# A change to a kernel

A Trainium2 kernel in raw Bass. Each change is traced through the code before it is run; then its result is given, and at the end why.

## The inputs

From the reference program:

~~~python
kernel_name = 'mk_gnn_resnorm_d4_gnn_r8_d4e65b'
~~~

The reference program's inputs, by name, type and shape:

~~~text
x: float32 [12500, 32]
src: int32 [400000]
dst: int32 [400000]
edge_attr_3: float32 [400000, 3]
edge_attr_32: float32 [400000, 32]
edge_weight: float32 [400000]
L0_gnn_mu: float32 [32, 3]
L0_gnn_sigma: float32 [32, 3]
L0_gnn_W: float32 [32, 32]
L0_gnn_b: float32 [32]
L1_gnn_w1: float32 [1, 64]
L1_gnn_b1: float32 [64]
L1_gnn_w2: float32 [64, 384]
L1_gnn_b2: float32 [384]
L2_gnn_W1: float32 [96, 64]
L2_gnn_b1: float32 [64]
L2_gnn_W2: float32 [64, 32]
L2_gnn_b2: float32 [32]
~~~

## The kernel

This version passes the check below. Parts that the changes do not touch are left out, as marked.

~~~python
import math
from contextlib import ExitStack, contextmanager
import numpy as np
import concourse.bass as bass
from concourse import mybir
F32 = mybir.dt.float32
F16 = mybir.dt.float16
BF16 = mybir.dt.bfloat16
I32 = mybir.dt.int32
FP8 = mybir.dt.float8e4
U8 = mybir.dt.uint8
U16 = mybir.dt.uint16
# ... lines 13 to 15 left out
N, E, F = 12500, 400000, 32
P = 128
NB = 98
NP = NB * P
G = 196
T = 16
GE = T * P
EP = G * GE
ST = 4
CH = T // ST
SW = CH * P
SL = EP // ST
DEEP = 4
# ... lines 29 to 112 left out
def bc(ap, axis, n):
    a = ap.unsqueeze(axis)
    shape = list(a.shape)
    shape[axis] = n
    return a.broadcast_to(shape)
# ... lines 118 to 123 left out
def gnn_kernel(nc, a, out):
# ... lines 125 to 129 left out
    def S(name):
        if name not in sems:
            keep = name.startswith(lasting)
            sems[name] = spare.pop() if spare and not keep else ctx.enter_context(nc.semaphore(f"{name}_{next(serial)}"))
        return sems[name]
# ... lines 135 to 141 left out
    def sb(stack, name, shape, dt=F32):
        made[0] += 1
        return stack.enter_context(nc.sbuf_tensor(f"{name}_{made[0]}", shape, dt))
    def ps(stack, name, shape, dt=F32):
        made[0] += 1
        return stack.enter_context(nc.psum_tensor(f"{name}_{made[0]}", shape, dt))
# ... lines 148 to 161 left out
    d_tab = dram("d_tab", (NP, F))
# ... lines 163 to 180 left out
    with ctx:
# ... lines 182 to 331 left out
        with ExitStack() as st, nc.Block() as block:
# ... lines 333 to 367 left out
            before = sb(st, "before", [NB, P])
# ... lines 369 to 402 left out
            def _(e):
# ... lines 404 to 472 left out
                e.tensor_tensor(below[:, :, :], part[:, :, :], bc(nodes[:, :], 2, FB), ALU.is_le).then_inc(S("vc"), 1)
# ... lines 474 to 510 left out
                for to, of in ((endi, st2), (starti, st3)):
# ... lines 512 to 526 left out
                    e.tensor_scalar(to[:, :], rc[:, :], -SW, 2, ALU.bitwise_and, ALU.logical_shift_left).then_inc(S("vc"), 1)
                    e.tensor_scalar(rb[:, :], rc[:, :], P - 1, 4, ALU.bitwise_and, ALU.logical_shift_left).then_inc(S("vc"), 1)
                    e.tensor_scalar(rc[:, :], rc[:, :], SW - P, 5, ALU.bitwise_and, ALU.arith_shift_right).then_inc(S("vc"), 1)
# ... lines 530 to 626 left out
        def scatter_starts(e, of=slice(0, NB)):
# ... lines 628 to 634 left out
        with ExitStack() as st:
# ... lines 636 to 651 left out
            with nc.Block() as block:
# ... lines 653 to 773 left out
                def _(e):
                    e.sem_inc(S("fpk"), 2)
                    for b in range(NSB):
# ... lines 777 to 780 left out
                        e.activation(keys[:, :, :, b], pk[b % 2][:, :, :], ACT.Copy).then_inc(S("kc"), 1)
# ... lines 782 to 797 left out
        def head_buffers(st, part, share=None):
# ... lines 799 to 941 left out
        def count_out(e, A, c, u):
# ... lines 943 to 952 left out
            e.activation(A["stage"][h][:, :, WN // 4 * v:WN // 4 * (v + 1)],
                         A["pw"][w % 2][:, 0:KW].rearrange("p (h d) -> p h d", d=WN // 4), ACT.Copy).then_inc(S("n_ev"), 1)
# ... lines 955 to 992 left out
        def layer_norm(e, of=slice(0, NB)):
# ... lines 994 to 999 left out
            e.tensor_tensor(T1[:, of, :], T1[:, of, :], bc(st1[:, of], 2, F), ALU.subtract).then_inc(S("vc"), 1)
# ... lines 1001 to 1017 left out
            e.tensor_tensor(XN[:, of, :], T1[:, of, :], bc(st3[:, of], 2, F), ALU.mult).then_inc(S("vc"), 1)
            e.wait_ge(S("vc"), 1)
            e.sem_inc(S("vc"), -1)
        def ln_sqrt(e, of=slice(0, NB)):
# ... lines 1022 to 1035 left out
            e.sem_inc(S("is"), -16)
# ... lines 1037 to 1047 left out
        def scan_buffers(st, deep, own=True, wide=1):
            b = {}
            b["row"] = [sb(st, f"row{n}", [P, wide * SW]) for n in range(deep)]
            b["sc"] = [sb(st, f"sc{k}", [P, SW]) for k in range(2)]
            b["so"] = [sb(st, f"so{k}", [P, T, F]) for k in range(2)]
            if own:
                b["pb"] = [ps(st, f"pb{k}", [P, T, F]) for k in range(2)]
            return b
        def scan_dve(e, b, n, src, op0, op1, wide=1):
            k, d, w = n % 2, n // wide, n % wide
            e.wait_ge(S("tp"), 1)
            e.sem_inc(S("tp"), -1)
            if w == 0:
                e.wait_ge(S(f"row{d}"), 64)
                e.sem_inc(S(f"row{d}"), -64)
            e.wait_ge(S(f"fsc{k}"), 1)
            e.sem_inc(S(f"fsc{k}"), -1)
            e.wait_ge(S("carry"), 1)
            e.sem_inc(S("carry"), -1)
            e.tensor_tensor_scan(b["sc"][k][:, :], b["row"][d][:, w * SW:(w + 1) * SW], src, b["sc"][1 - k][:, SW - 1:SW],
                                 op0, op1).then_inc(S("sc"), 1)
        def scan_back(e, b, n, wide=1):
            k = n % 2
            e.wait_ge(S("sc"), 1)
            e.sem_inc(S("sc"), -1)
# ... lines 1073 to 1076 left out
            e.wait_ge(S(f"fpb{h}"), 1)
            e.sem_inc(S(f"fpb{h}"), -1)
            for j in range(CH):
                last = e.transpose(b["pb"][h][:, j * ST:(j + 1) * ST, :], b["sc"][k][:, j * P:(j + 1) * P], ident[:, :])
            last.then_inc(S(f"pb{h}"), 1)
        def scan_store(e, b, s, k):
            h = k % len(b["pb"])
            e.wait_ge(S(f"pb{h}"), 1)
            e.sem_inc(S(f"pb{h}"), -1)
# ... lines 1086 to 1088 left out
            e.activation(b["so"][k][:, :, :], b["pb"][h][:, :, :], ACT.Copy).then_inc(S("so"), 1)
            e.wait_ge(S("so"), 1)
            e.sem_inc(S("so"), -1)
            e.sem_inc(S(f"fpb{h}"), 1)
            e.dma_start(scan_v[bass.ds(s, 1), :, :, :].rearrange("a p t f -> (a p) t f"), b["so"][k][:, :, :]
                        ).then_inc(S(f"st{k}"), 16)
        def scan_start(b, first):
            def dve(e):
                e.memset(b["sc"][1][:, SW - 1:SW], first).then_inc(S("vc"), 1)
# ... lines 1098 to 1102 left out
            def pe(e):
                for k in range(len(b["pb"])):
                    e.sem_inc(S(f"fpb{k}"), 1)
# ... lines 1106 to 1112 left out
        def scan_finish(b):
# ... lines 1114 to 1119 left out
            def pe(e):
                for k in range(len(b["pb"])):
                    e.wait_ge(S(f"fpb{k}"), 1)
                    e.sem_inc(S(f"fpb{k}"), -1)
# ... lines 1124 to 1135 left out
        def add_tails(e, tails, of=slice(0, NB)):
# ... lines 1137 to 1145 left out
        with ExitStack() as st:
# ... lines 1147 to 1149 left out
            sc = [sb(st, f"sc{k}", [P, SW]) for k in range(2)]
# ... lines 1151 to 1180 left out
            tp = ps(edges, "tp", [P, SW])
# ... lines 1182 to 1186 left out
            pb = tp[:, :].rearrange("p (t f) -> p t f", f=F)
            count_psum(edges, A)
            pm = ps(edges, "pm", [P, T, F])
            with nc.Block() as block:
                @block.sync
                def _(e):
# ... lines 1193 to 1205 left out
                    def load(a_, q):
# ... lines 1207 to 1209 left out
                        load_src(e, s_i[k][:, :], a_, q).then_inc(S(f"le{k}"), 16)
                        e.dma_start(ea3[k][:, :, :].rearrange("p (c j) x -> p c (j x)", c=ST),
                                    ea3_v[bass.ds(a_, 1), :, :, q * CH * 3:(q + 1) * CH * 3]
                                    .rearrange("a p c x -> (a p) c x")).then_inc(S(f"le{k}"), 16)
                        e.wait_ge(S(f"fid{k}"), 1)
                        e.sem_inc(S(f"fid{k}"), -1)
                        e.dma_start(ids[k][:, :].rearrange("h (c n) -> h c n", c=ST),
                                    d_ids.rearrange("h (c n) -> h c n", c=ST)[:, :, bass.ds(s * SW, SW)]
# ... lines 1218 to 1224 left out
                        for c in range(ST):
                            e.dma_start(row[k][F * c:F * (c + 1), :], rows(m_v[c, bass.ds(s * SW, SW)], F)
# ... lines 1227 to 1249 left out
                def _(e):
                    for i in range(BANKS):
                        prime(e, S(f"bank{i}"))
                    def scatters(it, k):
# ... lines 1254 to 1258 left out
                        for t in range(T):
# ... lines 1260 to 1266 left out
                            e.indirect_dma_start(out=d_acc[i],
                                                 out_offset=bass.IndirectOffsetOnAxis(ap=ix[k][:, t:t + 1], axis=0),
# ... lines 1269 to 1284 left out
                def _(e):
# ... lines 1286 to 1314 left out
                    def frames(g0, first=False):
# ... lines 1316 to 1369 left out
                    def one(k, g, first=False, n=0, w=0):
# ... lines 1371 to 1373 left out
                        e.wait_ge(S(f"le{k}"), 32)
                        e.sem_inc(S(f"le{k}"), -32)
# ... lines 1376 to 1395 left out
                        e.wait_ge(S("tp"), 1)
                        e.sem_inc(S("tp"), -1)
# ... lines 1398 to 1401 left out
                        e.tensor_tensor_scan(sc[k][:, :], row[k][:, :], tp[:, :], sc[1 - k][:, SW - 1:SW], ALU.mult, ALU.add
                                             ).then_inc(S("sc"), 1)
# ... lines 1404 to 1407 left out
                        for c in range(ST):
                            e.wait_ge(S("sr"), 1)
                            e.sem_inc(S("sr"), -1)
                            e.tensor_tensor(eq[k][:, c * CH:(c + 1) * CH, :], sr[:, :, :],
                                            bc(sf[k][:, c * CH:(c + 1) * CH], 2, P), ALU.is_equal).then_inc(S("eqd"), 1)
# ... lines 1413 to 1424 left out
                        e.wait_ge(S("sc"), 1)
                        e.sem_inc(S("sc"), -1)
# ... lines 1427 to 1431 left out
                        e.tensor_tensor(mT[:, :], gp[1][:, :], sc[k][:, :], ALU.mult).then_inc(S("mT"), 1)
                        counts(3)
                    def chunk(c, n, at):
                        for g in range(8):
                            one(g % 2, g, n=n, w=4 * g)
                        frames(0)
# ... lines 1438 to 1443 left out
                    frames(4, first=True)
# ... lines 1445 to 1453 left out
                def _(e):
# ... lines 1455 to 1459 left out
                    def one(k, early=None):
# ... lines 1461 to 1463 left out
                        e.activation(eT[:, :, :], pe_, ACT.Copy).then_inc(S("ev"), 1)
# ... lines 1465 to 1480 left out
                        e.activation(eqb[:, :, :], eq[k][:, :, :], ACT.Copy).then_inc(S("eqb"), 1)
# ... lines 1482 to 1484 left out
                    def out(k):
                        e.wait_ge(S("pb"), 1)
                        e.sem_inc(S("pb"), -1)
                        e.sem_inc(S("fmT"), 1)
                        e.activation(ms[:, :, :], pb, ACT.Copy).then_inc(S("ms"), 1)
                    def move(k):
# ... lines 1491 to 1495 left out
                        e.activation(mo[k].rearrange("p (t f) -> p t f", f=F), pm[:, :, :], ACT.Copy).then_inc(S(f"mo{k}"), 1)
# ... lines 1497 to 1531 left out
                def _(e):
# ... lines 1533 to 1538 left out
                    def one(k, first=False, n=0, w=0):
# ... lines 1540 to 1547 left out
                        for j in range(CH):
                            last = e.transpose(tp[:, j * P:(j + 1) * P], xe[k][:, j * P:(j + 1) * P], ident[:, :])
                        last.then_inc(S("tp"), 1)
# ... lines 1551 to 1557 left out
                        for c in range(ST):
                            e.matmul(sr[:, :, :].rearrange("p j q -> p (j q)"), two[:, :], ids[k][:, c * SW:(c + 1) * SW],
# ... lines 1560 to 1587 left out
                        for j in range(CH):
                            last = e.transpose(pb[:, j * ST:(j + 1) * ST, :], mT[:, j * P:(j + 1) * P], ident[:, :])
                        last.then_inc(S("pb"), 1)
# ... lines 1591 to 1614 left out
            pa = [ps(st, f"pa{i}", [P, 4, P]) for i in range(2)]
            po = [ps(st, f"po{i}", [P, 16, F]) for i in range(2)]
            with nc.Block() as block:
# ... lines 1618 to 1637 left out
                def _(e):
                    e.wait_ge(S("lb"), 16)
                    e.sem_inc(S("lb"), -16)
                    e.tensor_tensor(XN[:, :, :], XN[:, :, :], bc(brow[:, :], 1, NB), ALU.add).then_inc(S("vc"), 1)
# ... lines 1642 to 1693 left out
                def _(e):
# ... lines 1695 to 1699 left out
                    def turned(j):
# ... lines 1701 to 1705 left out
                        e.activation(aT[k][0:m, 0:n, :], pa[k][0:m, 0:n, :], ACT.Copy).then_inc(S("ca"), 1)
                        e.wait_ge(S("ca"), 1)
                        e.sem_inc(S("ca"), -1)
# ... lines 1709 to 1718 left out
        with ExitStack() as st:
            COPIES = 6
            b = scan_buffers(st, DEEP, own=False)
            begin, finish = scan_start(b, 0.0), scan_finish(b)
            s_i = [sb(st, f"s_i{n}", [P, T], I32) for n in range(DEEP)]
# ... lines 1724 to 1730 stand in the diff
            w2t = [sb(st, f"w2t{n}", [P, 384]) for n in range(3)]
            b2t = [sb(st, f"b2t{n}", [P, 384]) for n in range(4)]
            b2p = [sb(st, f"b2p{n}", [P, 384], BF16) for n in range(3)]
            b2s = sb(st, "b2s", [P, 384], BF16)
            onesr = sb(st, "onesr", [P, P], BF16)
            w1c = sb(st, "w1c", [P, 1])
            b1c = sb(st, "b1c", [P, 1])
# ... lines 1738 to 1754 stand in the diff
            with nc.Block() as block:
                @block.sync
                def _(e):
                    begin["sp"](e)
                    for n in range(DEEP):
                        e.sem_inc(S(f"fl{n}"), 1)
                        e.sem_inc(S(f"fw{n}"), 1)
                        e.sem_inc(S(f"fe{n}"), 1)
# ... lines 1763 to 1776 left out
                    def load(a_, n, sources=True):
# ... lines 1778 to 1780 left out
                        for h in range(2):
                            e.dma_start(wrow[n][64 * h:64 * h + 64, :].rearrange("h (c n) -> h c n", c=2),
                                        bc(w_v[2 * h:2 * h + 2, bass.ds(s * SW, SW)], 0, 64)).then_inc(S(f"w{n}"), 16)
                        if sources:
                            load_sources(a_, n)
                        e.wait_ge(S(f"fe{n}"), 1)
                        e.sem_inc(S(f"fe{n}"), -1)
                        e.dma_start(e9[n][:, :, :, :].rearrange("p k t i -> p (k t i)"),
                                    d_fr[bass.ds(s + 4, 1), :, :].rearrange("a p x -> (a p) x")).then_inc(S(f"le{n}"), 16)
# ... lines 1790 to 1805 left out
                    for n in range(DEEP):
# ... lines 1807 to 1809 left out
                        e.sem_inc(S(f"fw{n}"), -1)
                        e.wait_ge(S(f"fe{n}"), 1)
                        e.sem_inc(S(f"fe{n}"), -1)
# ... lines 1813 to 1827 stand in the diff
                                e.sem_inc(S("half"), -1)
                            landed = group * 64 + t // 4 * 16
# ... lines 1830 to 1836 stand in the diff
                    with e.Fori(0, G // 4 - 1) as it:
                        for n in range(4):
                            gathers((n + 1) % 4, it * 4 + n + 1)
                    for n in range(1, 4):
                        gathers(n, G - 4 + n)
# ... lines 1842 to 1849 stand in the diff
                @block.vector
                def _(e):
                    e.memset(onesr[:, :], 1.0).then_inc(S("vz"), 1)
# ... lines 1853 to 1878 left out
                    for k in range(2):
                        e.sem_inc(S(f"fmg{k}"), 1)
                    def head(n, count):
# ... lines 1882 to 1892 stand in the diff
                        j, t = u % 2, slice(u, T, 8)
                        e.wait_ge(S("pR"), 1)
                        e.sem_inc(S("pR"), -1)
                        if u < 2:
                            to = PP[:, u, :, :, :]
                            e.tensor_tensor(to[:, :, :, 0:16], pR[j][:, :, 0:256].rearrange("p t (r c) -> p t c r", c=16),
                                            bc(FG[k][:, t, :], 3, 16), ALU.mult)
                            for o in range(2):
                                last = e.tensor_tensor(to[:, :, :, 16 + 8 * o:24 + 8 * o],
                                                       pR[j][:, :, 256:384].rearrange("p t (u c) -> p t c u", c=16),
                                                       bc(FX[k][:, u, :, o, :], 3, 8), ALU.mult)
# ... lines 1904 to 1906 left out
                        e.tensor_tensor(to[:, :, 0:16, :], pR[j][:, :, 0:256].rearrange("p t (r c) -> p t r c", c=16),
                                        bc(FG[k][:, t, :], 2, 16), ALU.mult)
                        e.tensor_tensor(to[:, :, 16:32, :].rearrange("p t (o u) c -> p t o u c", o=2),
                                        bc(pR[j][:, :, 256:384].rearrange("p t (u c) -> p t u c", c=16), 2, 2),
                                        bc(FX[k][:, u, :, :, :], 3, 8), ALU.mult).then_inc(S(f"Pr{j}"), 1)
                    def sums(k, u):
# ... lines 1913 to 1916 left out
                        e.tensor_reduce(Q[k][:, :, u:T:8, :].rearrange("p r t u -> p t r u"),
                                        Pr[u % 3].rearrange("p t (r u) c -> p t r u c", u=8), axis=X, op=ALU.add
                                        ).then_inc(S("vq"), 1)
                    def tail(n, part):
                        k = n % 2
                        if part == 0:
                            e.wait_ge(S("vq"), 3)
                            e.sem_inc(S("vq"), -3)
# ... lines 1925 to 1942 stand in the diff
                        e.sem_inc(S(f"fmg{n % 2}"), 1)
                    def step(n, count=0, first=False, last=False):
                        k = n % 2
                        e.wait_ge(S("hf"), 1)
                        e.sem_inc(S("hf"), -1)
                        if not first:
                            e.wait_ge(S("qc"), 2)
                            e.sem_inc(S("qc"), -2)
                        for u in range(8):
# ... lines 1952 to 1955 left out
                            if not first:
                                if u == 0:
                                    sums(1 - k, 7)
                                if u in (1, 2, 3):
# ... lines 1960 to 1966 stand in the diff
                    head(0, 64)
                    step(0, 128, first=True)
                    with e.Fori(0, G // 4 - 1) as it:
# ... lines 1970 to 1984 left out
                @block.scalar
                def _(e):
                    begin["act"](e)
# ... lines 1988 to 1993 stand in the diff
                        k = n % 2
                        e.wait_ge(S(f"w{n}"), 32)
                        e.sem_inc(S(f"w{n}"), -32)
                        e.wait_ge(S(f"fH{k}"), 1)
# ... lines 1998 to 2010 stand in the diff
                                         turned[:, 1:3, 8 * h:8 * h + 8, :].rearrange("p o u v -> p u o v"), ACT.Copy
                                         ).then_inc(S("ca"), 1)
                        e.activation(FX[k][:, :, :, 0, 8:16], turned[:, 2, :, :].rearrange("p (h u) v -> p u h v", h=2),
                                     ACT.Copy, scale=-1.0).then_inc(S("ca"), 1)
                        e.activation(FX[k][:, :, :, 1, 8:16], turned[:, 1, :, :].rearrange("p (h u) v -> p u h v", h=2),
                                     ACT.Copy).then_inc(S("ca"), 1)
# ... lines 2017 to 2023 stand in the diff
                        e.sem_inc(S("pQ"), -1)
                        for h in range(2):
                            e.activation(Q[k][:, :, 8 * h:8 * h + 2, :].rearrange("p r t u -> p t r u"),
                                         pQ[:, :, h, :].rearrange("p t (r u) -> p t r u", u=8), ACT.Copy
                                         ).then_inc(S("qc"), 1)
                    def scalars(k):
                        e.wait_ge(S("qd"), 1)
# ... lines 2031 to 2051 stand in the diff
                    scalars(0)
                    early_sums(1)
                    scan_store(e, b, G - 2, 0)
                    scalars(1)
                    scan_store(e, b, G - 1, 1)
# ... lines 2057 to 2062 stand in the diff
                    finish["act"](e)
                @block.tensor
                def _(e):
                    begin["pe"](e)
# ... lines 2067 to 2072 left out
                    def radial(n, u, past):
# ... lines 2074 to 2085 left out
                        for j in range(2):
                            half = slice(64 * j, 64 * j + 64)
                            e.matmul(pR[u % 2][:, j, 0:384], onesr[half, :], b2s[half, :], start=True, stop=False)
                        for j in range(2):
                            half = slice(64 * j, 64 * j + 64)
                            last = e.matmul(pR[u % 2][:, j, 0:384], H[k][half, u * P:(u + 1) * P], w2[half, :],
                                            start=False, stop=True)
                        last.then_inc(S("pR"), 1)
                    def early_sums(c0, c1):
                        for c in range(c0, c1):
                            last = e.matmul(pQ[:, :, :, :].rearrange("p u t r -> p (u t) r"), ident[:, :],
                                            PP[:, :, :, c, :].rearrange("p u t r -> p (u t) r"), start=(c == 0), stop=(c == 15))
                        if c1 == 16:
                            last.then_inc(S("pQ"), 1)
                    def turn(i0, i1):
# ... lines 2101 to 2103 left out
                        for i in range(i0, i1):
                            last = e.matmul(turned[:, :, :, :].rearrange("p k t v -> p (k t v)"), ident[:, :],
                                            hp[:, i, :, :, :].rearrange("p k t v -> p (k t v)"), start=(i == 0), stop=(i == 2))
                        if i1 == 3:
                            last.then_inc(S("turned"), 1)
                    def columns(n):
                        k = n % 2
                        e.wait_ge(S(f"mg{k}"), 1)
# ... lines 2112 to 2118 stand in the diff
                        for j in range(CH):
                            last = e.transpose(tp[k][:, j * P:(j + 1) * P],
                                               mg[k][:, j * ST:(j + 1) * ST, :].rearrange("p c f -> p (c f)"), ident[:, :])
                        last.then_inc(S("tp"), 1)
                    def back(n):
                        k = n % 2
                        e.wait_ge(S("sc"), 1)
                        e.sem_inc(S("sc"), -1)
                        e.sem_inc(S("carry"), 1)
                        e.sem_inc(S(f"frow{n}"), 1)
                        for j in range(CH):
                            last = e.transpose(b["pb"][k][:, j * ST:(j + 1) * ST, :], b["sc"][k][:, j * P:(j + 1) * P],
                                               ident[:, :])
                        last.then_inc(S(f"pb{k}"), 1)
                    def step(n, past=2, last=False):
                        radial(n, 0, past)
                        radial(n, 1, past)
                        if past > 1:
                            back((n + 2) % 4)
                        radial(n, 2, past)
                        radial(n, 3, past)
# ... lines 2140 to 2170 left out
            with nc.Block() as block:
# ... lines 2172 to 2188 left out
                def _(e):
# ... lines 2190 to 2194 left out
                    for j, of in enumerate(PIECES):
                        gathered_piece(e, j)
                        add_tails(e, tails, of)
                        e.tensor_tensor(AG[:, of, :], AG[:, of, :], bc(mask[:, of], 2, F), ALU.mult).then_inc(S("vc"), 1)
# ... lines 2199 to 2234 left out
        with ExitStack() as st:
# ... lines 2236 to 2242 left out
            xg = [sb(edges, f"xg{n}", [P, T, F]) for n in range(DEEP)]
            XT = sb(edges, "XT", [P, SW])
            Wa = sb(edges, "Wa", [P, P])
            ef = [sb(edges, f"ef{d}", [P, 4 * CH, 2, P]) for d in range(2)]
            mU = [sb(edges, f"mU{d}", [P, 2, 4 * SW]) for d in range(2)]
            U = [[sb(edges, f"U{k}{q}", [P, SW]) for q in range(2)] for k in range(2)]
            hh = [sb(edges, f"hh{q}", [P, SW]) for q in range(2)]
# ... lines 2250 to 2252 left out
            up = ps(edges, "up", [P, SW])
            hb = [ps(edges, f"hb{q}", [P, SW]) for q in range(2)]
            vp = ps(edges, "vp", [P, SW])
            xp = ps(edges, "xp", [P, SW])
            b["pb"] = [ps(edges, "pb", [P, T, F])]
            A = count_buffers(edges, LATE)
            count_psum(edges, A)
            with nc.Block() as block:
                @block.sync
                def _(e):
# ... lines 2263 to 2283 left out
                    load_init(e, [U[1][c // 2][F * (c % 2):F * (c % 2 + 1), SW - 1:SW] for c in range(ST)])
                    def load_rows(a_, d):
                        for c in range(ST):
                            e.dma_start(mU[d][F * (c % 2):F * (c % 2 + 1), c // 2, :], rows(m_v[c, bass.ds(a_ * 4 * SW, 4 * SW)], F)
# ... lines 2288 to 2290 left out
                        for c in range(ST):
                            e.dma_start(b["row"][d][F * c:F * (c + 1), :], rows(mb_v[c, bass.ds(a_ * 4 * SW, 4 * SW)], F)
                                        ).then_inc(S(f"row{d}"), 16)
                    def load_edges(a_, d):
                        for w in range(4):
                            e.dma_start(ef[d][:, w * CH:(w + 1) * CH, :, 0:64].rearrange("p j q x -> p (j q) x"),
                                        exp_v[bass.ds(a_ * 4 + w, 1), :, :, :].rearrange("a p (n c) f -> (a p) n (c f)", c=2)
                                        ).then_inc(S(f"le{d}"), 16)
                        for c in range(ST):
                            e.dma_start(ef[d][:, :, c // 2, 64 + F * (c % 2):64 + F * (c % 2 + 1)],
                                        ea32_v[c, bass.ds(a_, 1), :, :].rearrange("a p (j f) -> (a p) j f", f=F)
                                        ).then_inc(S(f"le{d}"), 16)
# ... lines 2303 to 2323 left out
                def _(e):
                    count_start(e, A)
                    for n in range(DEEP):
                        e.sem_inc(S(f"fxg{n}"), 1)
                    def gathers(r):
# ... lines 2329 to 2332 left out
                        e.wait_ge(S(f"fxg{n}"), 1)
                        e.sem_inc(S(f"fxg{n}"), -1)
                        for j in range(CH):
                            for c in range(ST):
                                col = c * T + w * CH + j
                                e.indirect_dma_start(out=xg[n][:, j * ST + c, :], out_offset=None, in_=d_tab,
# ... lines 2339 to 2345 left out
                    for n in range(DEEP):
                        e.wait_ge(S(f"fxg{n}"), 1)
                        e.sem_inc(S(f"fxg{n}"), -1)
# ... lines 2349 to 2351 left out
                def _(e):
                    clear = [Wbc[:, :], Wa[:, :], W2[:, :]]
                    for q in range(2):
                        clear += [mU[d][64:P, q, :] for d in range(2)]
                        clear += [U[k][q][64:P, SW - 1:SW] for k in range(2)]
# ... lines 2357 to 2364 left out
                    def spread(r, q):
# ... lines 2366 to 2371 left out
                        e.tensor_tensor_scan(U[k][q][:, :], mU[d][:, q, w * SW:(w + 1) * SW], up[:, :],
                                             U[1 - k][q][:, SW - 1:SW], ALU.mult, ALU.add).then_inc(S("U"), 1)
                    def scan(r):
                        scan_dve(e, b, r, vp[:, :], ALU.min, ALU.max, wide=4)
# ... lines 2376 to 2399 left out
                def _(e):
# ... lines 2401 to 2407 left out
                    def features():
                        e.wait_ge(S("xp"), 1)
                        e.sem_inc(S("xp"), -1)
                        e.activation(XT[:, :], xp[:, :], ACT.Copy).then_inc(S("XT"), 1)
# ... lines 2412 to 2441 left out
                def _(e):
# ... lines 2443 to 2445 left out
                    def turn(r, q):
                        n, d = r % 4, r // 4
                        if q == 0 and n == 0:
                            e.wait_ge(S(f"le{d}"), 128)
                            e.sem_inc(S(f"le{d}"), -128)
# ... lines 2451 to 2453 left out
                    def features(r, count):
# ... lines 2455 to 2457 left out
                        for j in range(CH):
                            last = e.transpose(xp[:, j * P:(j + 1) * P],
                                               xg[n][:, j * ST:(j + 1) * ST, :].rearrange("p c f -> p (c f)"), ident[:, :])
                        last.then_inc(S("xp"), 1)
                    def second(q):
# ... lines 2463 to 2465 left out
                        if q == 1:
                            last.then_inc(S("tp"), 1)
                    def step(r, q, first=False, last=False):
# ... lines 2469 to 2471 left out
                        if q == 0:
                            e.wait_ge(S("XT"), 1)
                            e.sem_inc(S("XT"), -1)
                            e.sem_inc(S(f"fxg{r % 4}"), 1)
# ... lines 2476 to 2517 left out
            with nc.Block() as block:
# ... lines 2519 to 2526 left out
                def _(e):
# ... lines 2528 to 2540 left out
                    for j, of in enumerate(PIECES):
                        n = of.stop - of.start
                        gathered_piece(e, j)
                        for c in range(ST - 1):
                            e.tensor_tensor(T1[:, of, :], bc(upto[:, c, of], 2, F), bc(tails[:, c, :], 1, n), ALU.min
# ... lines 2546 to 2551 left out
                        e.tensor_tensor(AG[:, of, :], AG[:, of, :], bc(b2r[:, :], 1, n), ALU.add).then_inc(S("vc"), 1)
                        e.wait_ge(S("vc"), 1)
                        e.sem_inc(S("vc"), -1)
                        e.tensor_tensor(AG[:, of, :], AG[:, of, :], bc(upto[:, ST - 1, of], 2, F), ALU.min).then_inc(S("vc"), 1)
# ... lines 2556 to 2564 left out
                        e.tensor_tensor(AG[:, of, :], XN[:, of, :], bc(norm[:, of], 2, F), ALU.mult).then_inc(S("vc"), 1)
# ... lines 2566 to 2590 left out
        with ExitStack() as st:
# ... lines 2592 to 2600 left out
            pacc = [ps(st, f"pacc{j}", [P, 512]) for j in range(2)]
            pdeg = [ps(st, f"pdeg{j}", [P, 512]) for j in range(2)]
            pt = [ps(st, f"pt{j}", [P, QB, 4, F]) for j in range(2)]
            ptd = [ps(st, f"ptd{j}", [P, QB, 4]) for j in range(2)]
# ... lines 2605 to 2741 left out
            def finish(e, i, q, last=False, check=None):
# ... lines 2743 to 2753 left out
                else:
                    e.tensor_tensor(h, pt[k][:, 0:n, 0, :], bc(norm9[:, blocks], 2, F), ALU.mult).then_inc(S("vc"), 1)
# ... lines 2756 to 2768 left out
                e.tensor_tensor(h, h, bc(norm[:, blocks], 2, F), ALU.mult).then_inc(S("vc"), 1)
# ... lines 2770 to 2935 left out
        with ExitStack() as st:
# ... lines 2937 to 2939 left out
            xg = [sb(st, f"xg{k}", [P, T, F]) for k in range(2)]
            tp = [ps(st, f"tp{j}", [P, SW]) for j in range(2)]
# ... lines 2942 to 2944 left out
            with nc.Block() as block:
# ... lines 2946 to 2974 left out
                def _(e):
                    def gathers(k):
                        e.wait_ge(S(f"li{k}"), 16)
                        e.sem_inc(S(f"li{k}"), -16)
                        e.wait_ge(S(f"fxg{k}"), 1)
                        e.sem_inc(S(f"fxg{k}"), -1)
# ... lines 2981 to 2985 left out
                    with steps(e):
                        for k in range(2):
                            e.sem_inc(S(f"fxg{k}"), 1)
# ... lines 2989 to 2991 left out
                        for k in range(2):
                            e.wait_ge(S(f"fxg{k}"), 1)
                            e.sem_inc(S(f"fxg{k}"), -1)
# ... lines 2995 to 3008 left out
                def _(e):
                    with steps(e):
                        begin["dve"](e)
                        with e.Fori(0, G // 2) as it:
                            for k in range(2):
                                scan_dve(e, b, k, tp[k][:, :], ALU.mult, ALU.add)
                                e.sem_inc(S(f"fxg{k}"), 1)
# ... lines 3016 to 3021 left out
                        e.tensor_tensor(AG[:, :, :], AG[:, :, :], bc(norm9[:, :], 2, F), ALU.mult).then_inc(S("vc"), 1)
# ... lines 3023 to 3030 left out
                        e.tensor_tensor(T1[:, :, :], AG[:, :, :], bc(norm[:, :], 2, F), ALU.mult).then_inc(S("vc"), 1)
# ... lines 3032 to 3045 left out
                def _(e):
                    with steps(e):
                        begin["pe"](e)
                        with e.Fori(0, G // 2) as it:
                            for k in range(2):
# ... lines 3051 to 3057 left out
                                end.then_inc(S("tp"), 1)
# ... lines 3059 to 3083 left out
def sort_edges(nc, a, S, sb, ps, v):
# ... lines 3085 to 3101 left out
    for first in (True, False):
        scat = "scat0" if first else "scat1"
        with ExitStack() as st, nc.Block() as block:
# ... lines 3105 to 3131 left out
            def _(e):
# ... lines 3133 to 3148 left out
                with repeat(e, times(e)) as g:
                    e.wait_ge(S("posi"), 1)
                    e.sem_inc(S("posi"), -1)
                    for t in range(T):
                        e.indirect_dma_start(out=d_rec[0 if first else 1],
                                             out_offset=bass.IndirectOffsetOnAxis(ap=posi[:, t:t + 1], axis=0),
# ... lines 3155 to 3158 left out
            def _(e):
# ... lines 3160 to 3165 left out
                def digits():
# ... lines 3167 to 3180 left out
                    e.tensor_tensor(O[:, :, :], bc(v["iota"][:, :], 1, T), bc(dgf[:, :], 2, P), ALU.is_equal).then_inc(S("vc"), 1)
# ... lines 3182 to 3315 left out
~~~

## The check

Each version is built for the chip and then run in the instruction-level simulator with its race detector on. The run must end, and the outputs must be finite and agree with the reference within bounds. A version can fail by a data race, a semaphore race, a deadlock, NaN or inf, wrong values, a read of memory that it has not written, or a refusal by the build. The simulator fills memory that was never written with NaN and refuses most reads of bytes that still belong to an earlier tile.

## Change 1, to the kernel above

~~~diff
--- before.py
+++ after.py
@@ -1724,7 +1724,7 @@
             e9 = [sb(st, f"e9{n}", [P, 3, T, 3]) for n in range(DEEP)]
             wrow = [sb(st, f"wrow{n}", [P, GE // 2]) for n in range(DEEP)]
             H = [sb(st, f"H{k}", [P, GE // 2]) for k in range(2)]
-            xg = [sb(st, f"xg{k}", [P, T, F]) for k in range(2)]
+            xg = [sb(st, f"xg{n}", [P, T, F]) for n in range(DEEP)]
             mg = [sb(st, f"mg{k}", [P, T, F]) for k in range(2)]
             tails = sb(st, "tails", [P, ST - 1, F])
             w2 = sb(st, "w2", [P, 384])
@@ -1738,17 +1738,21 @@
             FG = [sb(st, f"FG{k}", [P, T, 16]) for k in range(2)]
             FX = [sb(st, f"FX{k}", [P, T // 2, 2, 2, 16]) for k in range(2)]
             hp = sb(st, "hp", [P, 3, 3, T, 8])
-            tv = sb(st, "tv", [P, 3, T, 8, 3])
+            tv = sb(st, "tv", [P, 2, T, 8, 3])
             Pr = [t[:, 0:64, :].rearrange("p a f -> p (a f)")[:, j * 1024:(j + 1) * 1024]
                   .rearrange("p (t r c) -> p t r c", t=2, c=16) for t, j in ((AG, 0), (AG, 1), (T1, 0))]
             PP = sb(st, "PP", [P, 2, 2, 16, F])
             Q = [sb(st, f"Q{k}", [P, 4, T, 8]) for k in range(2)]
             edges = ExitStack()
             st.enter_context(edges)
-            pR = [ps(edges, f"pR{j}", [P, 2, 512]) for j in range(2)]
+            pR4 = ps(edges, "pR", [P, 4, 512])
+            pR = [pR4[:, 2 * j:2 * j + 2, :] for j in range(2)]
+            tvP = pR4[:, 0:3, 384:512].rearrange("p o (t u) -> p t u o", u=8)
             tp = [ps(edges, f"tp{j}", [P, SW]) for j in range(2)]
             turned = ps(edges, "turned", [P, 3, T, 8])
-            pQ = ps(edges, "pQ", [P, 2, 2, F])
+            pX = ps(edges, "pX", [P, 512])
+            pQ = pX[:, 0:128].rearrange("p (u t r) -> p u t r", u=2, t=2)
+            eP = [pX[:, 128 + 144 * k:272 + 144 * k].rearrange("p (k t i) -> p k t i", k=3, i=3) for k in range(2)]
             b["pb"] = [t[:, :].rearrange("p (t f) -> p t f", f=F) for t in tp]
             def by_stream(of):
                 return of[:, :, :].rearrange("p (j c) x -> p c j x", c=ST)
@@ -1813,15 +1817,15 @@
                     finish["sp"](e)
                 @block.gpsimd
                 def _(e):
+                    for n in range(DEEP):
+                        e.sem_inc(S(f"fxg{n}"), 1)
                     for k in range(2):
-                        e.sem_inc(S(f"fxg{k}"), 1)
                         e.sem_inc(S("half"), 1)
                     def gathers(n, group):
-                        k = n % 2
                         e.wait_ge(S(f"li{n}"), 16)
                         e.sem_inc(S(f"li{n}"), -16)
-                        e.wait_ge(S(f"fxg{k}"), 1)
-                        e.sem_inc(S(f"fxg{k}"), -1)
+                        e.wait_ge(S(f"fxg{n}"), 1)
+                        e.sem_inc(S(f"fxg{n}"), -1)
                         for t in range(T):
                             if t == T // 2:
                                 e.wait_ge(S("half"), 1)
@@ -1830,7 +1834,7 @@
                             if not (type(landed) is int and landed == 0):
                                 e.wait_ge(S(f"gx{t % 4}"), landed)
                                 e.sem_inc(S("past_" + e.engine.name), 1)
-                            e.indirect_dma_start(out=xg[k][:, t, :], out_offset=None, in_=d_tab,
+                            e.indirect_dma_start(out=xg[n][:, t, :], out_offset=None, in_=d_tab,
                                                  in_offset=bass.IndirectOffsetOnAxis(ap=s_i[n][:, t:t + 1], axis=0)
                                                  ).then_inc(S(f"gx{t % 4}"), 16)
                     gathers(0, 0)
@@ -1842,8 +1846,9 @@
                     for k in range(2):
                         e.wait_ge(S("half"), 1)
                         e.sem_inc(S("half"), -1)
-                        e.wait_ge(S(f"fxg{k}"), 1)
-                        e.sem_inc(S(f"fxg{k}"), -1)
+                    for n in range(DEEP):
+                        e.wait_ge(S(f"fxg{n}"), 1)
+                        e.sem_inc(S(f"fxg{n}"), -1)
                     for q in range(4):
                         e.wait_ge(S(f"gx{q}"), G * 64)
                         e.inc_swdge_sem([S(f"gx{q}")], [G * 64], mode="sub")
@@ -1882,11 +1887,11 @@
                         for q in range(4):
                             e.wait_ge(S(f"gx{q}"), count)
                             e.sem_inc(S("past_" + e.engine.name), 1)
-                        e.wait_ge(S(f"le{n}"), 16)
-                        e.sem_inc(S(f"le{n}"), -16)
-                        of = xg[n % 2][:, :, 8:32].rearrange("p t (v i) -> p t v i", i=3)
+                        e.wait_ge(S(f"eP{n % 2}"), 1)
+                        e.sem_inc(S(f"eP{n % 2}"), -1)
+                        of = xg[n][:, :, 8:32].rearrange("p t (v i) -> p t v i", i=3)
                         for i in range(3):
-                            last = e.tensor_tensor(hp[:, i, :, :, :], bc(of[:, :, :, i], 1, 3), bc(e9[n][:, :, :, i], 3, 8),
+                            last = e.tensor_tensor(hp[:, i, :, :, :], bc(of[:, :, :, i], 1, 3), bc(eP[n % 2][:, :, :, i], 3, 8),
                                                    ALU.mult)
                         last.then_inc(S("hd"), 1)
                     def products(k, u):
@@ -1925,18 +1930,21 @@
                             e.wait_ge(S(f"fmg{k}"), 1)
                             e.sem_inc(S(f"fmg{k}"), -1)
                             e.sem_inc(S("qd"), 1)
-                            e.tensor_tensor(tv[:, :, :, :, :], bc(Q[k][:, 1:4, :, :], 4, 3), bc(e9[n][:, :, :, :], 3, 8),
+                            e.tensor_tensor(tvP, bc(Q[k][:, 1, :, :], 3, 3), bc(eP[k][:, 0, :, :], 2, 8), ALU.mult
+                                            ).then_inc(S("tz"), 1)
+                            e.tensor_tensor(tv[:, :, :, :, :], bc(Q[k][:, 2:4, :, :], 4, 3), bc(eP[k][:, 1:3, :, :], 3, 8),
                                             ALU.mult).then_inc(S("tz"), 1)
                         elif part == 1:
-                            e.wait_ge(S("tz"), 1)
-                            e.sem_inc(S("tz"), -1)
-                            e.tensor_tensor(tv[:, 0, :, :, :], tv[:, 0, :, :, :], tv[:, 1, :, :, :], ALU.add
-                                            ).then_inc(S("tz"), 1)
+                            e.wait_ge(S("tz"), 2)
+                            e.sem_inc(S("tz"), -2)
+                            e.sem_inc(S(f"feP{k}"), 1)
+                            e.tensor_tensor(tvP, tvP, tv[:, 0, :, :, :], ALU.add).then_inc(S("tz"), 1)
                         else:
                             e.wait_ge(S("tz"), 1)
                             e.sem_inc(S("tz"), -1)
-                            of = tv[:, :, :, :, :].rearrange("p k (c j) u o -> p k c j (u o)", c=ST)
-                            e.tensor_tensor(by_stream(mg[k])[:, :, :, 8:32], of[:, 0, :, :, :], of[:, 2, :, :, :], ALU.add
+                            e.tensor_tensor(by_stream(mg[k])[:, :, :, 8:32].rearrange("p c j (u o) -> p c j u o", o=3),
+                                            tvP.rearrange("p (c j) u o -> p c j u o", c=ST),
+                                            tv[:, 1, :, :, :].rearrange("p (c j) u o -> p c j u o", c=ST), ALU.add
                                             ).then_inc(S(f"mg{k}"), 1)
                     def scan(n):
                         scan_dve(e, b, n, tp[n % 2][:, :], ALU.mult, ALU.add)
@@ -1960,7 +1968,7 @@
                                     tail((n + 3) % 4, u - 1)
                                 if u == 6:
                                     scan((n + 3) % 4)
-                            if u == 2 and not last:
+                            if u == 4 and not last:
                                 head((n + 1) % 4, count)
                             if u > 2:
                                 sums(k, u - 1)
@@ -1988,6 +1996,7 @@
                     for k in range(2):
                         e.sem_inc(S(f"fH{k}"), 1)
                         e.sem_inc(S(f"ff{k}"), 1)
+                        e.sem_inc(S(f"feP{k}"), 1)
                     e.wait_ge(S("lw"), 64)
                     e.sem_inc(S("lw"), -64)
                     def hidden(n):
@@ -1998,13 +2007,25 @@
                         e.sem_inc(S(f"fH{k}"), -1)
                         e.activation(H[k][:, :], wrow[n][:, :], ACT.Relu, bias=b1c[:, 0:1],
                                      scale=w1c[:, 0:1]).then_inc(S(f"H{k}"), 1)
+                    def frames(n):
+                        k = n % 2
+                        e.wait_ge(S(f"le{n}"), 16)
+                        e.sem_inc(S(f"le{n}"), -16)
+                        e.wait_ge(S(f"feP{k}"), 1)
+                        e.sem_inc(S(f"feP{k}"), -1)
+                        e.activation(eP[k], e9[n][:, :, :, :], ACT.Copy).then_inc(S(f"eC{k}"), 1)
+                    def framed(n):
+                        e.wait_ge(S(f"eC{n % 2}"), 1)
+                        e.sem_inc(S(f"eC{n % 2}"), -1)
+                        e.sem_inc(S(f"eP{n % 2}"), 1)
+                        e.sem_inc(S(f"fe{n}"), 1)
                     def spread(n):
                         k = n % 2
                         e.wait_ge(S("turned"), 1)
                         e.sem_inc(S("turned"), -1)
                         e.wait_ge(S(f"ff{k}"), 1)
                         e.sem_inc(S(f"ff{k}"), -1)
-                        e.activation(FG[k][:, :, 0:8], xg[k][:, :, 0:8], ACT.Copy).then_inc(S("ca"), 1)
+                        e.activation(FG[k][:, :, 0:8], xg[n][:, :, 0:8], ACT.Copy).then_inc(S("ca"), 1)
                         e.activation(FG[k][:, :, 8:16], turned[:, 0, :, :], ACT.Copy).then_inc(S("ca"), 1)
                         for h in range(2):
                             e.activation(FX[k][:, :, h, :, 0:8],
@@ -2017,7 +2038,7 @@
                         e.wait_ge(S("ca"), COPIES)
                         e.sem_inc(S("ca"), -COPIES)
                         e.sem_inc(S("hf"), 1)
-                        e.sem_inc(S(f"fxg{k}"), 1)
+                        e.sem_inc(S(f"fxg{n}"), 1)
                         e.sem_inc(S(f"fl{n}"), 1)
                     def early_sums(k):
                         e.wait_ge(S("pQ"), 1)
@@ -2031,21 +2052,29 @@
                         e.sem_inc(S("qd"), -1)
                         e.activation(by_stream(mg[k])[:, :, :, 0:8], Q[k][:, 0, :, :].rearrange("p (c j) u -> p c j u", c=ST),
                                      ACT.Copy).then_inc(S("ms"), 1)
+                    frames(0)
+                    framed(0)
                     hidden(0)
                     spread(0)
+                    frames(1)
+                    framed(1)
                     hidden(1)
                     early_sums(0)
                     spread(1)
                     with e.Fori(0, G // 4 - 1) as it:
                         for n in range(4):
                             scalars(n % 2)
+                            frames((n + 2) % 4)
                             hidden((n + 2) % 4)
+                            framed((n + 2) % 4)
                             early_sums((n + 1) % 2)
                             spread((n + 2) % 4)
                             scan_store(e, b, it * 4 + n, n % 2)
                     for n in range(2):
                         scalars(n)
+                        frames(n + 2)
                         hidden(n + 2)
+                        framed(n + 2)
                         early_sums(1 - n)
                         spread(n + 2)
                         scan_store(e, b, G - 4 + n, n)
@@ -2057,6 +2086,8 @@
                     for k in range(2):
                         e.wait_ge(S(f"ff{k}"), 1)
                         e.sem_inc(S(f"ff{k}"), -1)
+                        e.wait_ge(S(f"feP{k}"), 1)
+                        e.sem_inc(S(f"feP{k}"), -1)
                     for k in range(2):
                         e.wait_ge(S(f"fH{k}"), 1)
                         e.sem_inc(S(f"fH{k}"), -1)
@@ -2112,7 +2143,6 @@
                         e.sem_inc(S(f"mg{k}"), -1)
                         e.wait_ge(S("ms"), 1)
                         e.sem_inc(S("ms"), -1)
-                        e.sem_inc(S(f"fe{n}"), 1)
                         e.sem_inc(S(f"ff{k}"), 1)
                         e.wait_ge(S(f"fpb{k}"), 1)
                         e.sem_inc(S(f"fpb{k}"), -1)
~~~

### Trace

1. Hunks in order.
- `xg` goes from 2 to `DEEP` = 4 buffers of [P,T,F].
- `tv` shrinks to [P,2,T,8,3]. `pR` becomes one 4-bank tensor `pR4`. `tvP` is columns 384:512 of its banks 0, 1 and 2. `pX` is one bank holding `pQ` (columns 0:128) and `eP[0..1]` (128:272 and 272:416).
- GpSimd: `fxg{n}` for four n, primed, waited and drained.
- Vector `head` waits `eP{k}` instead of `le{n}` and reads `eP`. `tail` writes `tvP` and `tv`, counts `tz` 2, and raises `feP{k}`. `head` moves from u == 2 to u == 4.
- Scalar: new `frames` and `framed`, semaphores `eC`, `eP`, `feP`, and `fe{n}` raised here. `spread` reads `xg[n]`.
- Scalar drain gains `feP`. Tensor `columns` loses its `fe{n}` increment.

2. Space. In PSUM, `pR4` takes 4 banks, `tp` 2, `turned` 1 (384 words) and `pX` 1, so 8 in all. The old layout also had 2·2+2+1+1 = 8. `pX` uses 416 of 512 words. In SBUF, `xg` adds 2·2048 = 4096 bytes per partition and `tv` gives back 128·3·4 = 1536, so growth is 2560 bytes. The total cannot be formed from the printed lines.

3. Are shapes and operands legal? Part 0: `bc(Q[k][:, 1, :, :], 3, 3)` is [P,16,8,3], `bc(eP[k][:, 0, :, :], 2, 8)` is [P,16,8,3], and `tvP` is [P,16,8,3] with strides 8, 1, 512. The second multiply is [P,2,16,8,3]; k and t of `eP` merge (48 = 16·3), leaving three free dims. In part 2 the output merges to c, j, 24, `tvP` to 128 by 3, and `tv` to one run. The passing products of `FX` and `pR` likewise need a different merge for each operand, so operands are folded separately. Each Vector instruction has one PSUM tensor input at most, which the Trainium skill's PSUM page requires, and every PSUM write is fp32.

4. Are the values right? The old sum was (Q1·e0 + Q2·e1) + Q3·e2. Now `tvP` holds Q1·e0, `tv[:,0]` Q2·e1 and `tv[:,1]` Q3·e2, added in the same order. Group n fills `eP[n % 2]` from `e9[n]` before `head(n)`. The values agree.

5. Can `eP[k]` be overwritten while still wanted? Group 0: `frames(0)` takes feP0 from 1 to 0, writes eP[0], and raises eC0; `framed(0)` passes it on as eP0. `head(0)` takes eP0. `tail(0, 0)` reads eP[0] in step 1; `tail(0, 1)` waits `tz` 2, so both readers have finished, then raises feP0. `frames(2)` takes it. A middle group n repeats this with n+2. At the end, tails of G-2 and G-1 leave both `feP` at 1, which the two new drain waits consume. The chain closes.

6. `fe{n}` and `le{n}`. `frames` consumes `le{n}` 16, and `framed` raises `fe{n}` only after the copy finished. Prologue groups 0 and 1, loop groups 2 to G-3, then G-2 and G-1 make G increments. The removed increment in `columns` also came once per group. No later reader of `e9[n]` remains on the printed lines, since both Vector uses now take `eP`.

7. `xg`. `gathers(n)` writes `xg[n]` after `fxg{n}`; `spread(n)` raises `fxg{n}` after its copies. `head(n)` read `xg[n]` earlier, and `turned` follows its `hd`. Could running ahead let `gx` counts mix? For group g and t, the issue first waits `landed` = 64g + 16(t//4) on `gx{t % 4}`, so one DMA per semaphore is in flight. Four drains match four buffers.

8. Could Vector and Scalar lock? In step n+1, `scalars(n)` needs `qd` from u = 1, `frames(n+2)` needs `feP` from u = 2, and `head(n+2)` at u = 4 needs `framed(n+2)`. That is acyclic between these two. The Tensor side waits `hd` in `turn`; its place among radials 4 to 7 is in left-out lines, so whether head at u == 4 is too late for it cannot be settled. If `turn` preceded the radial 4 that Vector consumes before `head`, it would hang. No printed line shows that.

9. Who else touches the banks of `tvP`? Radial u writes `pR[u % 2][:, j, 0:384]`: even u in banks 0 and 1, odd u in banks 2 and 3, on all partitions. Steady step n+1: Tensor runs radial 0, radial 1, `back`, radial 2, radial 3. Vector runs u = 0, then u = 1, with `tail(n, 0)` writing `tvP` in banks 0, 1 and 2. Radial 2 needs pR[0] free, which Vector's u = 0 products read last; its printed neighbours ask nothing of `tail(n, 0)`. So radial 2 can write banks 0 and 1 while Vector writes 384:512 of the same banks.

10. Is there an order by another path? `tz`, `feP` and `qd` go to Vector or Scalar, none to Tensor. The first signal from the tail chain to Tensor is `mg{k}` at part 2, consumed in `columns`, which comes after radials 2 and 3 in the order of use: Vector's u = 2 and u = 3 work needs them before part 2. The waits inside `radial` are left out but unchanged, and would have to cover an access that did not exist. Part 1 at u = 2 likewise reads and writes banks 0 to 2 beside radial 3 in banks 2 and 3. The bytes are disjoint, yet the PSUM page names bank × quadrant as the unit of collision, disjoint columns included.

11. `pX` has the same trouble. Tensor's `early_sums` accumulates `pQ` in columns 0:128 while Vector's tail and `head` read `eP` and Scalar's `frames` writes it. `frames(n+2)` waits `le` and `feP`, not the `pQ` matmuls of group n+1, which depend on products 0 and 1 of that step. At u = 2 `feP` is raised just when Tensor can start those sums. The start matmul clears written bits of the bank only; `eP` data survives, so values stay right but the bank has two unordered users.

12. Weighing. Data flow, counts, shapes and bank totals hold. The hidden place of `turn` leaves a possible hang, without evidence. The strongest fault is two engines sharing the banks of `pR4` and of `pX` with no semaphore between them, met in the first steady step. The forecast is a PSUM bank conflict reported as a race; a pass remains possible if the detector compares bytes only.

Verdict before the run: it fails with a data race (chance of passing: 35 in 100).

### Result

The version failed with a data race.

~~~text
PsumBankConflict: PSUM bank conflict (core 0): PE WRITE(pX_244) and the earlier Activation WRITE(pX_244) both use PSUM bank 7, partitions 0-31, and nothing orders them: the earlier instruction is Activation instruction #2109 and engine PE is only synchronized with Activation instructions through #2108.
Prior Instruction I-26504 : ACT Activation out=[dt.float32@pX_244_set+272:[[512, 128], [1, 144]]] in=[dt.float32@e91_200_set:[[144, 128], [1, 144]], 0, 1, 0] func=ActivationFunctionType.Copy  update:S[pk_17]++1
Current Instruction I-26929 :  PE Matmult out=[dt.float32@pX_244_set:[[512, 128], [1, 128]]] in=[dt.float32@PP_237_set:[[2048, 128], [512, 4], [1, 32]], dt.float32@ident_1_set:[[128, 128], [1, 128]]] start_tensor_calc=True stop_tensor_calc=False tile_size=(128, 128) tile_position=(0, 0) 
~~~

## Trying a fix

Step 11 found it: bank 7 is `pX`; ACT #2109 is `frames(1)` writing `eP[1]` (+272), and PE's `start=True` `pQ` matmul knows ACT only through #2108. Steps 9 and 10 find `tvP` alike. No bank is spare, so both move to SBUF.

~~~diff
--- before.py
+++ after.py
@@ -1744,14 +1744,12 @@
             PP = sb(st, "PP", [P, 2, 2, 16, F])
             Q = [sb(st, f"Q{k}", [P, 4, T, 8]) for k in range(2)]
+            tvP = sb(st, "tvP", [P, T, 8, 3])[:, :, :, :]
+            eP = [sb(st, f"eP{k}", [P, 3, T, 3])[:, :, :, :] for k in range(2)]
             edges = ExitStack()
             st.enter_context(edges)
-            pR4 = ps(edges, "pR", [P, 4, 512])
-            pR = [pR4[:, 2 * j:2 * j + 2, :] for j in range(2)]
-            tvP = pR4[:, 0:3, 384:512].rearrange("p o (t u) -> p t u o", u=8)
+            pR = [ps(edges, f"pR{j}", [P, 2, 512]) for j in range(2)]
             tp = [ps(edges, f"tp{j}", [P, SW]) for j in range(2)]
             turned = ps(edges, "turned", [P, 3, T, 8])
-            pX = ps(edges, "pX", [P, 512])
-            pQ = pX[:, 0:128].rearrange("p (u t r) -> p u t r", u=2, t=2)
-            eP = [pX[:, 128 + 144 * k:272 + 144 * k].rearrange("p (k t i) -> p k t i", k=3, i=3) for k in range(2)]
+            pQ = ps(edges, "pQ", [P, 2, 2, F])
             b["pb"] = [t[:, :].rearrange("p (t f) -> p t f", f=F) for t in tp]
             def by_stream(of):
~~~

No Vector or Scalar operand of the frames or tails remains in a bank that TensorE writes; the `eP`, `feP`, `eC` and `tz` counts still order the same data in SBUF. The four `xg` buffers and the early release of `e9` stay. SBUF grows by 1536 + 1152 = 2688 bytes per partition, and the later edge phase prints larger buffers. The main risk is a hang: `head` at u == 4 may come too late for the left-out `turn` calls. Chance of passing: 77 in 100.

The patched version passed the check.

The pass confirms that with `eP` and `tvP` in SBUF the check finds no bank conflict, and that `head` at `u == 4` does not hang; nothing was run on a chip. The `tvP` half was not tested alone and rests on left-out `radial` waits. The patch cures the fault but gives up the PSUM placement of both. To keep `eP` in `pX`, every two accesses to that bank by different engines would need an order, Vector's `eP` reads against Scalar's `frames` writes and `pQ` reads included; no run tried that.

## Why change 1 failed

Bank × quadrant is the unit, by message and PSUM page, even for disjoint words. The `hf` chain to the sums carries Scalar's work only up to `spread(0)`; `frames(1)` follows it. Before the change `pQ` had its bank alone, and `e9` lay in SBUF. On a chip the PSUM page says such an overlap raises `PSUM_COLLISION` and can drop the Scalar write; not run.

The trace in hindsight. The forecast was right, and step 11 decided it. Its pair, `frames(n+2)` beside group n+1's sums, is the reported one with n = -1: `frames(1)` beside, by the `hf` chain, group 0's sums. Its "values stay right" holds for the written bits only, since a Scalar write that collides on a chip can be lost. Step 12 is false in "met in the first steady step": the Scalar write is in the prologue, and the conflict comes before any tail runs. It also ranked `pR4` beside `pX`; steps 9 and 10 rest partly on left-out `radial` waits, and no run reports that conflict. Step 8's doubt is settled: the patched version keeps `head` at `u == 4` and the run ends.

To carry over. When a change packs buffers that different engines use into one PSUM bank, check that every two accesses by different engines to the same bank × quadrant are ordered, prologue calls included, even where the columns are disjoint.
